# Placement of the output-projection bias load and its residual adds between the slot-attention and self-attention phases

A Trainium2 kernel in Tile, reviewed for correctness before it was run.

## The reference

~~~python
import numpy as np
import jax
import jax.numpy as jnp
def _softmax(x, axis=-1):
    return jax.nn.softmax(x, axis=axis)
def _gelu(x):
    return jax.nn.gelu(x, approximate=True)
def _silu(x):
    return jax.nn.silu(x)
def _sigmoid(x):
    return jax.nn.sigmoid(x)
def _layernorm(x, axis=-1, eps=1e-05):
    m = jnp.mean(x, axis=axis, keepdims=True)
    v = jnp.var(x, axis=axis, keepdims=True)
    return (x - m) / jnp.sqrt(v + eps)
def _scatter_add(tgt, idx, src, axis=0):
    return tgt.at[idx].add(src)
def _segment_sum(src, seg, n):
    return jax.ops.segment_sum(src, seg, n)
kernel_name = 'mk_perceiver_d1_seqx_r2_420c5b'
def setup_inputs(seed: int=0):
    np.random.seed(seed)
    _w = jnp.asarray
    def _rec_inputs():
        import jax
        import jax.numpy as jnp
        _rk = jax.random.key(seed)
        x = -9.806e-05 + 1 * jax.random.normal(jax.random.fold_in(_rk, 1), (8, 64, 512), jnp.float32)
        _lenS = 64 - jax.random.randint(jax.random.fold_in(_rk, 7), (8,), 0, max(1, 64 // 4) + 1, jnp.int32)
        _lenS2 = 1601 - jax.random.randint(jax.random.fold_in(_rk, 8), (8,), 0, max(1, 1601 // 4) + 1, jnp.int32)
        _ctx_1024P = jax.random.normal(jax.random.fold_in(_rk, 11), (8, 16, 512), jnp.float32)
        _ctx_1024c = jax.random.dirichlet(jax.random.fold_in(_rk, 511), 0.3 * jnp.ones((16,), jnp.float32), (8, 1601))
        _ctx_1024t = jnp.einsum('bsk,bkd->bsd', _ctx_1024c, _ctx_1024P)
        _ctx_1024t = _ctx_1024t * jax.lax.rsqrt(jnp.mean(jnp.square(_ctx_1024t)) + 1e-12) * 0.953939
        ctx_1024 = -1.52775e-05 + 0.999936 * (_ctx_1024t + 0.3 * jax.random.normal(jax.random.fold_in(_rk, 611), (8, 1601, 512), jnp.float32))
        return (x, ctx_1024)
    x, ctx_1024 = _rec_inputs()
    def _L0_xattn_setup():
        import jax, jax.numpy as jnp
        import numpy as np
        D = 512
        NUM_ITERS = 3
        EPS = 1e-06
        SCALE = D ** (-0.5)
        def rmsnorm(x, w, eps=EPS):
            return x * jax.lax.rsqrt(jnp.mean(x * x, axis=-1, keepdims=True) + eps) * w
        def gru_cell(x, h, wih, whh, bih, bhh):
            gx = x @ wih.T + bih
            gh = h @ whh.T + bhh
            xr, xz, xn = jnp.split(gx, 3, axis=-1)
            hr, hz, hn = jnp.split(gh, 3, axis=-1)
            r = jax.nn.sigmoid(xr + hr)
            z = jax.nn.sigmoid(xz + hz)
            n = jnp.tanh(xn + r * hn)
            return (1.0 - z) * n + z * h
        key = jax.random.key(seed)
        ks = jax.random.split(key, 8)
        B, K, M, d = (8, 64, 2048, D)
        w_std = d ** (-0.5)
        return {'slots': jax.random.normal(ks[0], (B, K, d), jnp.float32), 'P': jax.random.normal(ks[1], (B, M, d), jnp.float32), 'Wq': jax.random.normal(ks[2], (d, d), jnp.float32) * w_std, 'Wk': jax.random.normal(ks[3], (d, d), jnp.float32) * w_std, 'Wv': jax.random.normal(ks[4], (d, d), jnp.float32) * w_std, 'gru_wih': jax.random.normal(ks[5], (3 * d, d), jnp.float32) * w_std, 'gru_whh': jax.random.normal(ks[6], (3 * d, d), jnp.float32) * w_std, 'gru_bih': jnp.zeros((3 * d,), jnp.float32), 'gru_bhh': jnp.zeros((3 * d,), jnp.float32), 'slot_norm_w': jnp.ones((d,), jnp.float32), 'input_norm_w': jnp.ones((d,), jnp.float32)}
    _L0_xattn_all = _L0_xattn_setup()
    _L0_xattn_in = {k: v for k, v in _L0_xattn_all.items() if k in ('Wq', 'Wk', 'Wv', 'gru_wih', 'gru_whh', 'gru_bih', 'gru_bhh', 'slot_norm_w', 'input_norm_w')}
    del _L0_xattn_all
    def _L0_attn_setup():
        import math
        import jax, jax.numpy as jnp
        import numpy as np
        HEADS = 16
        key = jax.random.key(seed)
        k1, k2, k3, k4, k5 = jax.random.split(key, 5)
        B, S, D = (2, 1024, 512)
        return {'x': jax.random.normal(k1, (B, S, D), dtype=jnp.float32), 'Wqkv': jax.random.normal(k2, (3 * D, D), dtype=jnp.float32) * (1.0 / math.sqrt(D)), 'bqkv': jax.random.normal(k3, (3 * D,), dtype=jnp.float32) * 0.02, 'Wo': jax.random.normal(k4, (D, D), dtype=jnp.float32) * (1.0 / math.sqrt(D)), 'bo': jax.random.normal(k5, (D,), dtype=jnp.float32) * 0.02}
    _L0_attn_all = _L0_attn_setup()
    _L0_attn_in = {k: v for k, v in _L0_attn_all.items() if k in ('Wqkv', 'bqkv', 'Wo', 'bo')}
    del _L0_attn_all
    def _L0_ffn_setup():
        import jax, jax.numpy as jnp
        import numpy as np
        BEST_K = 2
        def _expert(xf, w1, w3, w2):
            return jax.nn.silu(xf @ w1) * (xf @ w3) @ w2
        key = jax.random.key(seed)
        ks = jax.random.split(key, 9)
        E, S_sh, D, H = (8, 2, 512, 256)
        B, S = (2, 1024)
        w = lambda k, shape: jax.random.normal(k, shape, dtype=jnp.float32) * 0.02
        return {'x': jax.random.normal(ks[0], (B, S, D), dtype=jnp.float32), 'router_w': w(ks[1], (D, E)), 'router_b': jnp.zeros((E,), dtype=jnp.float32), 'routed_w1': w(ks[2], (E, D, H)), 'routed_w3': w(ks[3], (E, D, H)), 'routed_w2': w(ks[4], (E, H, D)), 'shared_w1': w(ks[5], (S_sh, D, H)), 'shared_w3': w(ks[6], (S_sh, D, H)), 'shared_w2': w(ks[7], (S_sh, H, D))}
    _L0_ffn_all = _L0_ffn_setup()
    _L0_ffn_in = {k: v for k, v in _L0_ffn_all.items() if k in ('router_w', 'router_b', 'routed_w1', 'routed_w3', 'routed_w2', 'shared_w1', 'shared_w3', 'shared_w2')}
    del _L0_ffn_all
    return {'x': x, 'ctx_1024': ctx_1024, 'L0_xattn_Wq': _L0_xattn_in['Wq'], 'L0_xattn_Wk': _L0_xattn_in['Wk'], 'L0_xattn_Wv': _L0_xattn_in['Wv'], 'L0_xattn_gru_wih': _L0_xattn_in['gru_wih'], 'L0_xattn_gru_whh': _L0_xattn_in['gru_whh'], 'L0_xattn_gru_bih': _L0_xattn_in['gru_bih'], 'L0_xattn_gru_bhh': _L0_xattn_in['gru_bhh'], 'L0_xattn_slot_norm_w': _L0_xattn_in['slot_norm_w'], 'L0_xattn_input_norm_w': _L0_xattn_in['input_norm_w'], 'L0_attn_Wqkv': _L0_attn_in['Wqkv'], 'L0_attn_bqkv': _L0_attn_in['bqkv'], 'L0_attn_Wo': _L0_attn_in['Wo'], 'L0_attn_bo': _L0_attn_in['bo'], 'L0_ffn_router_w': _L0_ffn_in['router_w'], 'L0_ffn_router_b': _L0_ffn_in['router_b'], 'L0_ffn_routed_w1': _L0_ffn_in['routed_w1'], 'L0_ffn_routed_w3': _L0_ffn_in['routed_w3'], 'L0_ffn_routed_w2': _L0_ffn_in['routed_w2'], 'L0_ffn_shared_w1': _L0_ffn_in['shared_w1'], 'L0_ffn_shared_w3': _L0_ffn_in['shared_w3'], 'L0_ffn_shared_w2': _L0_ffn_in['shared_w2']}
def reference(x, ctx_1024, L0_xattn_Wq, L0_xattn_Wk, L0_xattn_Wv, L0_xattn_gru_wih, L0_xattn_gru_whh, L0_xattn_gru_bih, L0_xattn_gru_bhh, L0_xattn_slot_norm_w, L0_xattn_input_norm_w, L0_attn_Wqkv, L0_attn_bqkv, L0_attn_Wo, L0_attn_bo, L0_ffn_router_w, L0_ffn_router_b, L0_ffn_routed_w1, L0_ffn_routed_w3, L0_ffn_routed_w2, L0_ffn_shared_w1, L0_ffn_shared_w3, L0_ffn_shared_w2):
    import jax
    import jax.numpy as jnp
    def _L0_xattn_ref(slots, P, Wq, Wk, Wv, gru_wih, gru_whh, gru_bih, gru_bhh, slot_norm_w, input_norm_w):
        import jax, jax.numpy as jnp
        import numpy as np
        D = 512
        NUM_ITERS = 3
        EPS = 1e-06
        SCALE = D ** (-0.5)
        def rmsnorm(x, w, eps=EPS):
            return x * jax.lax.rsqrt(jnp.mean(x * x, axis=-1, keepdims=True) + eps) * w
        def gru_cell(x, h, wih, whh, bih, bhh):
            gx = x @ wih.T + bih
            gh = h @ whh.T + bhh
            xr, xz, xn = jnp.split(gx, 3, axis=-1)
            hr, hz, hn = jnp.split(gh, 3, axis=-1)
            r = jax.nn.sigmoid(xr + hr)
            z = jax.nn.sigmoid(xz + hz)
            n = jnp.tanh(xn + r * hn)
            return (1.0 - z) * n + z * h
        Pn = rmsnorm(P, input_norm_w)
        k_proj = Pn @ Wk.T
        v_proj = Pn @ Wv.T
        for _ in range(NUM_ITERS):
            sn = rmsnorm(slots, slot_norm_w)
            q_proj = sn @ Wq.T
            scores = jnp.einsum('bkd,bmd->bkm', q_proj, k_proj) * SCALE
            attn = jax.nn.softmax(scores, axis=-2)
            attn = attn / (jnp.sum(attn, axis=-1, keepdims=True) + EPS)
            updates = jnp.einsum('bkm,bmd->bkd', attn, v_proj)
            slots = gru_cell(updates, slots, gru_wih, gru_whh, gru_bih, gru_bhh)
        return slots
    def _L0_attn_ref(x, Wqkv, bqkv, Wo, bo):
        import math
        import jax, jax.numpy as jnp
        import numpy as np
        HEADS = 16
        B, S, D = x.shape
        H = HEADS
        hd = D // H
        qkv = x @ Wqkv.T + bqkv
        qkv = qkv.reshape(B, H, S, 3 * hd)
        q, k, v = jnp.split(qkv, 3, axis=-1)
        scores = jnp.einsum('bhsd,bhtd->bhst', q, k) * (1.0 / math.sqrt(hd))
        attn = jax.nn.softmax(scores, axis=-1)
        vals = jnp.einsum('bhst,bhtd->bhsd', attn, v)
        vals = vals.reshape(B, S, D)
        return vals @ Wo.T + bo
    def _L0_ffn_ref(x, router_w, router_b, routed_w1, routed_w3, routed_w2, shared_w1, shared_w3, shared_w2):
        import jax, jax.numpy as jnp
        import numpy as np
        BEST_K = 2
        def _expert(xf, w1, w3, w2):
            return jax.nn.silu(xf @ w1) * (xf @ w3) @ w2
        B, S, D = x.shape
        T = B * S
        xf = x.reshape(T, D)
        logits = xf @ router_w + router_b
        topk_vals, topk_idx = jax.lax.top_k(logits, BEST_K)
        sparse = jnp.full_like(logits, -jnp.inf)
        sparse = sparse.at[jnp.arange(T)[:, None], topk_idx].set(topk_vals)
        gates = jax.nn.softmax(sparse, axis=-1)
        routed = jax.vmap(_expert, in_axes=(None, 0, 0, 0))(xf, routed_w1, routed_w3, routed_w2)
        routed_out = jnp.einsum('etd,te->td', routed, gates)
        shared_out = jax.vmap(_expert, in_axes=(None, 0, 0, 0))(xf, shared_w1, shared_w3, shared_w2).sum(axis=0)
        return (routed_out + shared_out).reshape(B, S, D)
    x = x + _L0_xattn_ref(_layernorm(x, axis=-1), ctx_1024, L0_xattn_Wq, L0_xattn_Wk, L0_xattn_Wv, L0_xattn_gru_wih, L0_xattn_gru_whh, L0_xattn_gru_bih, L0_xattn_gru_bhh, L0_xattn_slot_norm_w, L0_xattn_input_norm_w)
    x = x + _L0_attn_ref(_layernorm(x, axis=-1), L0_attn_Wqkv, L0_attn_bqkv, L0_attn_Wo, L0_attn_bo)
    x = x + _L0_ffn_ref(_layernorm(x, axis=-1), L0_ffn_router_w, L0_ffn_router_b, L0_ffn_routed_w1, L0_ffn_routed_w3, L0_ffn_routed_w2, L0_ffn_shared_w1, L0_ffn_shared_w3, L0_ffn_shared_w2)
    return x
_drawn_inputs = setup_inputs
def setup_inputs(seed=0):
    import zlib
    import numpy as np
    out = dict(_drawn_inputs(seed))
    spreads = {'L0_xattn_gru_bih': (0.0, 0.1),
     'L0_xattn_gru_bhh': (0.0, 0.1),
     'L0_xattn_slot_norm_w': (1.0, 0.6),
     'L0_xattn_input_norm_w': (1.0, 0.2),
     'L0_ffn_router_b': (0.0, 0.8)}
    factors = {'L0_attn_bqkv': 5.486,
     'L0_attn_bo': 3.748,
     'L0_ffn_router_w': 3.407,
     'L0_ffn_routed_w1': 3.013,
     'L0_ffn_routed_w3': 2.958,
     'L0_ffn_routed_w2': 2.958}
    for name, (base, spread) in spreads.items():
        noise = np.random.default_rng([zlib.crc32(name.encode()), seed]).standard_normal(out[name].shape)
        drawn = base * np.exp(spread * noise) if base else spread * noise
        out[name] = jnp.asarray(drawn.astype(out[name].dtype))
    for name, factor in factors.items():
        out[name] = (out[name] * factor).astype(out[name].dtype)
    return out
~~~

## The kernel before

This version deadlocked:

~~~text
DeadlockException: Deadlock detected!
Tile bo_b_4336 (needed by I-4337, InstDMACopy from kernel.py::87) is waiting for a slot of tag 'tail' of pool 'big' (bufs=2); all of that tag's slots are held by tail_6_3_Y2_4114, tail_7_3_Y2_4117.
If the tiles on a line above must be live at the same time, raise bufs= for their tag or give some of them another tag.
  line 825, in kernel: with tile.TileContext(nc) as tc:
~~~

~~~python
from contextlib import ExitStack
import concourse.bass as bass
import concourse.tile as tile
from concourse import mybir
from concourse.bass import ts
from concourse.masks import make_identity
from concourse._compat import with_exitstack
F32 = mybir.dt.float32
I32 = mybir.dt.int32
AF = mybir.ActivationFunctionType
ALU = mybir.AluOpType
AX = mybir.AxisListType
P = 128
D = 512
DC = D // P
B, S = 8, 64
NPAIR = B * S // P
M = 1601
MT = 12
TAIL = M - MT * P
NMT = MT + 1
ITERS = 3
HEADS, HD = 16, 32
E, E_SH, HF = 8, 2, 256
TOP = 2
NB = (TOP * B * S + E * (P - 1)) // P
RSQRT_SEED = 0x5F3759DF
GROUPS = ((0, 384), (384, 768), (768, 1152), (1152, M))
GW = max(hi - lo for lo, hi in GROUPS)
@with_exitstack
def perceiver_kernel(
    ctx: ExitStack,
    tc: tile.TileContext,
    x, ctxp, wq, wk, wv, wihT, whhT, bih, bhh, snw, inw,
    wqkvT, bqkv, woT, bo,
    rw, rb, w1, w3, w2, sw1, sw3, sw2,
    out,
):
    nc = tc.nc
    const = ctx.enter_context(tc.tile_pool(name="const", bufs=1))
    big = ctx.enter_context(tc.tile_pool(name="big", bufs=1))
    small = ctx.enter_context(tc.tile_pool(name="small", bufs=3))
    ps = ctx.enter_context(tc.tile_pool(name="ps", bufs=4, space=bass.MemoryType.PSUM))
    dram = ctx.enter_context(
        tc.tile_pool(name="dram", bufs=1, space=bass.MemoryType.DRAM)
    )
    phase = ctx.enter_context(ExitStack())
    def phase_pool(name):
        phase.close()
        return phase.enter_context(tc.tile_pool(name=name, bufs=1, reuse_waits="tile"))
    SLOTS = {"w": (7, 2048), "nat": (5, 4 * D), "ctxT": (5, 4 * D)}
    def chunk(name, tag="w"):
        bufs, width = SLOTS[tag]
        return big.tile([P, width], F32, tag=tag, name=name, bufs=bufs)
    def chunk3(name, tag="w", a=DC):
        return chunk(name, tag)[:, :2048].rearrange("p (a f) -> p a f", a=a)
    def bank(name, tag="ring"):
        return ps.tile([P, 512], F32, tag=tag, name=name)
    copies = [0]
    def evacuate(dst, src):
        copies[0] += 1
        if copies[0] % 2:
            nc.vector.tensor_copy(dst, src)
        else:
            nc.scalar.copy(dst, src)
    def rsqrt(dst, v, n, name):
        nc.vector.tensor_scalar(
            dst.bitcast(I32), v.bitcast(I32), 1, None, ALU.logical_shift_right
        )
        nc.vector.tensor_scalar(
            dst.bitcast(I32), dst.bitcast(I32), -1.0, float(RSQRT_SEED), ALU.mult, ALU.add
        )
        t = small.tile([P, 2 * NMT], F32, tag="newton", name=f"newton_{name}")[:, :n]
        for _ in range(3):
            nc.vector.tensor_mul(t, dst, dst)
            nc.vector.scalar_tensor_tensor(t, t, -0.5, v, ALU.mult, ALU.mult)
            nc.vector.scalar_tensor_tensor(dst, t, 1.5, dst, ALU.add, ALU.mult)
    ident = const.tile([P, P], F32, name="ident")
    make_identity(nc, ident)
    def transpose4(src, name, rows=P, tag="ring"):
        pt = bank(f"tr_{name}", tag).rearrange("p (c m) -> p c m", c=DC)
        for c in range(DC):
            nc.tensor.transpose(pt[:, c, :rows], src[:rows, ts(c, P)], ident[:rows, :rows])
        return pt[:, :, :rows]
    xall = const.tile([P, NPAIR, D], F32, name="xall")
    def queue(dst, src):
        return tc.keep_in_program_order(nc.sync.dma_start(dst, src))
    def load_w(src, j, name, eng=None, dst=None):
        t = chunk3(name) if dst is None else dst
        issue = eng if eng is queue else eng.dma_start
        issue(t, src[:, ts(j, 512)].rearrange("(c p) f -> p c f", p=P))
        return t
    wq_s, wk_s = chunk3("wq", "nat"), chunk3("wk", "nat")
    for c in range(DC):
        nc.scalar.dma_start(wq_s[:, c, :], wq[ts(c, P), :])
        nc.sync.dma_start(wk_s[:, c, :], wk[ts(c, P), :])
    snw_s = const.tile([P, DC], F32, name="snw_s")
    inw_s = const.tile([P, DC], F32, name="inw_s")
    with nc.allow_non_contiguous_dma(reason="two short vectors onto partitions"):
        nc.gpsimd.dma_start(snw_s, snw.rearrange("(c p) -> p c", p=P))
        nc.gpsimd.dma_start(inw_s, inw.rearrange("(c p) -> p c", p=P))
    nc.scalar.dma_start(xall, x.rearrange("(t p) d -> p t d", p=P))
    qscale = const.tile([P, DC], F32, name="qscale")
    nc.vector.tensor_scalar_mul(qscale, inw_s, float(D) ** -0.5)
    rw_s = const.tile([P, DC, E], F32, name="rw_s")
    nc.gpsimd.dma_start(rw_s, rw.rearrange("(c p) e -> p c e", p=P))
    rb_b = const.tile([P, E], F32, name="rb_b")
    nc.gpsimd.dma_start(rb_b, rb.partition_broadcast(P))
    ones = const.tile([P, 1], F32, name="ones")
    nc.gpsimd.memset(ones, 1.0)
    def matmul4(dst, lhsT, rhs, start=True, stop=True):
        for c in range(DC):
            nc.tensor.matmul(
                dst, lhsT=lhsT(c), rhs=rhs(c),
                start=start and c == 0, stop=stop and c == DC - 1,
            )
    wqk = chunk3("wqk")
    pw = [bank(f"pwqk_{dc}") for dc in range(DC)]
    for c in range(DC):
        for dc in range(DC):
            nc.tensor.matmul(
                pw[dc], lhsT=wq_s[:, c, ts(dc, P)], rhs=wk_s[:, c, :],
                start=c == 0, stop=c == DC - 1,
            )
    for dc in range(DC):
        nc.vector.tensor_scalar_mul(wqk[:, dc, :], pw[dc], snw_s[:, dc : dc + 1])
    def layernorm(src, name, n=1):
        mv = small.tile([P, NPAIR, 2], F32, tag="mv", name=f"mv_{name}")
        for i in range(n):
            st = small.tile([P, 6], F32, tag="bnst", name=f"bnst_{name}_{i}")
            nc.vector.bn_stats(st, src[:, i, :])
            nc.vector.bn_aggr(mv[:, i, :], st)
        v = small.tile([P, NPAIR], F32, tag="lnv", name=f"lnv_{name}")[:, :n]
        r = small.tile([P, NPAIR], F32, tag="lnr", name=f"lnr_{name}")[:, :n]
        nc.vector.tensor_scalar_add(v, mv[:, :n, 1], 1e-5)
        rsqrt(r, v, n, f"ln_{name}")
        return mv, r
    def normalised(dst, src, mv, r, i):
        nc.vector.tensor_scalar(
            dst, src, mv[:, i, 0:1], r[:, i : i + 1], ALU.subtract, ALU.mult
        )
    mv0, r0 = layernorm(xall, "in", NPAIR)
    kept = [
        [
            dram.tile([P, DC * (hi - lo)], F32, name=f"kept_{b}_{g}")
            for g, (lo, hi) in enumerate(GROUPS)
        ]
        for b in range(B)
    ]
    rms_of, inv_of = {}, {}
    lead = [(t, it) for t in (0, 2) for it in range(ITERS)]
    trail = [(t, it) for t in (1, 3) for it in range(ITERS)]
    stages = [("X", lead[0]), ("Y", lead[0])]
    for n in range(len(trail)):
        both = trail[n : n + 1] + lead[n + 1 : n + 2]
        stages += [("X", u) for u in both] + [("Y", u) for u in both]
    tiles = {}
    held = {"nat": 0, "tail": 0, "ctxT": 0}
    plan = {"nat": [], "tail": [], "ctxT": []}
    BUFS = {"nat": SLOTS["nat"][0], "tail": 2, "ctxT": SLOTS["ctxT"][0]}
    for pos, (half, (t, it)) in enumerate(stages):
        if half == "Y" or it == 0:
            for k in range(3):
                for j in range(2):
                    plan["nat"].append((pos, ("row", half, t, it, j, k)))
            for j in range(2):
                plan["tail"].append((pos, ("row", half, t, it, j, 3)))
        if half == "X":
            for g in range(len(GROUPS)):
                for j in range(2):
                    plan["ctxT"].append((pos, ("col" if it else "made", half, t, it, j, g)))
        if pos == 0:
            plan["nat"] += [(pos, ("w", n)) for n in ("wv", "wih_0", "wih_1", "wih_2")]
    def load(key):
        kind = key[0]
        if kind == "w":
            name = key[1]
            w, j = (wv, 0) if name == "wv" else (wihT, int(name[-1]))
            tiles[key] = load_w(w, j, name, queue, chunk3(name, "nat"))
            return
        half, t, it, j, k = key[1:]
        b, name = 2 * t + j, f"{2 * t + j}_{k}_{half}{it}"
        if kind == "col":
            lo, hi = GROUPS[k]
            ct = chunk(f"pT_{name}", "ctxT")[:, : DC * (hi - lo)]
            queue(ct, kept[b][k])
            tiles[key] = ct.rearrange("p (c m) -> p c m", c=DC)
        elif k < 3:
            c = chunk(f"pn_{name}", "nat").rearrange("p (a f) -> p a f", a=4)
            src = ctxp[b, : MT * P, :].rearrange("(p i) d -> p i d", i=MT)
            queue(c, src[:, 4 * k : 4 * k + 4, :])
            tiles[key] = c
        else:
            tl = big.tile([P, D], F32, tag="tail", name=f"tail_{name}", bufs=BUFS["tail"])
            queue(tl[:TAIL], ctxp[b, MT * P :, :])
            tiles[key] = tl
    def pump():
        while True:
            ready = [
                (q[0][0], tag) for tag, q in plan.items()
                if q and q[0][1][0] != "made" and held[tag] < BUFS[tag]
            ]
            if not ready:
                return
            tag = min(ready)[1]
            held[tag] += 1
            load(plan[tag].pop(0)[1])
    def done(tag, n=1):
        held[tag] -= n
        pump()
    def row_tile(half, t, it, j, i):
        c = tiles[("row", half, t, it, j, i // 4)]
        return c[:, i % 4, :] if i < MT else c[:TAIL]
    def row_used(i):
        if i % 4 == 3:
            done("nat")
        elif i == MT:
            done("tail")
    def prepare(t):
        ss = small.tile([P, NMT, 2], F32, tag="pss", name=f"pss_{t}", bufs=4)
        nc.gpsimd.memset(ss, 0.0)
        for g, (lo, hi) in enumerate(GROUPS):
            for j in range(2):
                b = 2 * t + j
                key = plan["ctxT"].pop(0)[1]
                assert key == ("made", "X", t, 0, j, g)
                held["ctxT"] += 1
                ct = chunk(f"pT_{b}_{g}_a", "ctxT")[:, : DC * (hi - lo)]
                c3 = ct.rearrange("p (c m) -> p c m", c=DC)
                for i in range(lo // P, (hi + P - 1) // P):
                    src = row_tile("X", t, 0, j, i)
                    k = src.shape[0]
                    junk = work.tile([P, D], F32, tag="junk", name=f"junk_{b}_{i}")
                    nc.scalar.activation(
                        junk[:k], src, AF.Square, accum_out=ss[:k, i, j : j + 1]
                    )
                    evacuate(
                        c3[:, :, i * P - lo : i * P - lo + k],
                        transpose4(src, f"p_{b}_{i}", k, "gate"),
                    )
                    row_used(i)
                nc.gpsimd.dma_start(kept[b][g], ct)
                tiles[key] = c3
        v = small.tile([P, NMT, 2], F32, tag="pv", name=f"pv_{t}", bufs=2)
        nc.vector.tensor_scalar(v, ss, 1.0 / D, 1e-6, ALU.mult, ALU.add)
        ri = const.tile([P, NMT, 2], F32, name=f"inv_{t}")
        flat = "p i j -> p (i j)"
        rsqrt(ri.rearrange(flat), v.rearrange(flat), 2 * NMT, f"p_{t}")
        rms = const.tile([P, NMT, 2], F32, name=f"rms_{t}")
        nc.vector.tensor_mul(rms, v, ri)
        inv_of[t], rms_of[t] = ri, rms
    bq_n = const.tile([3 * HEADS, 4, HD], F32, name="bq_n")
    for q in range(4):
        nc.gpsimd.dma_start(bq_n[:, q, :], bqkv.rearrange("(n c) -> n c", c=HD))
    bq_t = const.tile([P, 3 * HEADS], F32, name="bq_t")
    whh_s = [load_w(whhT, j, f"whh_{j}", nc.scalar) for j in range(3)]
    b_i = const.tile([P, 3 * D], F32, name="b_i")
    b_hn = const.tile([P, D], F32, name="b_hn")
    nc.gpsimd.dma_start(b_i, bih.partition_broadcast(P))
    nc.gpsimd.dma_start(b_hn, bhh[2 * D :].partition_broadcast(P))
    work = phase_pool("slot_work")
    b_h = work.tile([P, NMT * P], F32, tag="wide", name="b_h", bufs=3)[:, : 2 * D]
    nc.gpsimd.dma_start(b_h, bhh[: 2 * D].partition_broadcast(P))
    nc.vector.tensor_add(b_i[:, : 2 * D], b_i[:, : 2 * D], b_h)
    slots_of, sT_of = {}, {}
    def attend(t, it):
        n = f"{t}_{it}"
        slots = slots_of[t]
        sT = work.tile([P, DC, P], F32, tag="sT", name=f"sT_{n}", bufs=2)
        nc.vector.tensor_copy(sT, transpose4(slots, f"s_{n}"))
        sT_of[t] = sT
        ss = small.tile([P, 1], F32, tag="sss", name=f"sss_{n}")
        junk = work.tile([P, D], F32, tag="junk", name=f"junk_{n}")
        nc.scalar.activation(junk, slots, AF.Square, accum_out=ss)
        nc.vector.tensor_scalar(ss, ss, 1.0 / D, 1e-6, ALU.mult, ALU.add)
        ri = small.tile([P, 1], F32, tag="sri", name=f"sri_{n}")
        pq = bank(f"pq_{n}")
        matmul4(pq, lambda c: sT[:, c, :], lambda c: wqk[:, c, :])
        q = work.tile([P, D], F32, tag="nat", name=f"q_{n}", bufs=2)
        nc.scalar.copy(q, pq)
        rsqrt(ri, ss, 1, f"s_{n}")
        qT = work.tile([P, DC, P], F32, tag="quT", name=f"qT_{n}", bufs=2)
        nc.vector.tensor_mul(
            qT, transpose4(q, f"q_{n}"), qscale.unsqueeze(2).to_broadcast([P, DC, P])
        )
        raw = work.tile([P, NMT * P], F32, tag="wide", name=f"raw_{n}", bufs=3)
        for g, (lo, hi) in enumerate(GROUPS):
            sc = bank(f"sc_{n}_{g}")[:, : hi - lo]
            cols = [tiles[("col" if it else "made", "X", t, it, j, g)] for j in range(2)]
            for c in range(DC):
                for j in range(2):
                    nc.tensor.matmul(
                        sc[j * S : (j + 1) * S, :],
                        lhsT=qT[:, c, ts(j, S)], rhs=cols[j][:, c, :],
                        start=c == 0, stop=c == DC - 1,
                    )
            done("ctxT", 2)
            nc.scalar.mul(raw[:, lo:hi], sc, ri)
        e = work.tile([P, NMT * P], F32, tag="wide", name=f"e_{n}", bufs=3)
        mx = small.tile([P, 2 * NMT], F32, tag="mx", name=f"mx_{n}")
        sm = small.tile([P, 2 * NMT], F32, tag="sm", name=f"sm_{n}")
        inv = inv_of[t].rearrange("p i j -> p (i j)")
        rms = rms_of[t].rearrange("p i j -> p (i j)")
        part = work.tile([P, P], F32, tag="part", name=f"part_{n}", bufs=2)
        for lo in range(0, NMT, 4):
            hi = min(lo + 4, NMT)
            k = P if lo < MT else TAIL
            pt = bank(f"tr_e_{n}_{lo}")[:k, : (hi - lo) * P]
            for i in range(lo, hi):
                nc.tensor.transpose(pt[:, ts(i - lo, P)], raw[:, i * P : i * P + k], ident)
            r, w = slice(2 * lo, 2 * hi), 2 * (hi - lo)
            def rows3(v):
                return v.rearrange("p (r k) -> p r k", k=S)
            def wide(v):
                return v[:k, r].unsqueeze(2).to_broadcast([k, w, S])
            ee = rows3(e[:k, lo * P : hi * P])
            mxr, smr = mx[:k, r], sm[:k, r]
            nc.vector.reduce_max(mxr, rows3(pt), axis=AX.X)
            nc.vector.tensor_sub(ee, rows3(pt), wide(mx))
            nc.vector.tensor_mul(ee, ee, wide(inv))
            nc.scalar.activation(ee, ee, AF.Exp)
            nc.vector.reduce_sum(smr, ee, axis=AX.X)
            nc.vector.reciprocal(smr, smr)
            nc.vector.tensor_mul(smr, smr, inv[:k, r])
            nc.vector.tensor_mul(ee, ee, wide(sm))
            prod = raw[:k, lo * P : hi * P]
            nc.gpsimd.tensor_mul(rows3(prod), ee, wide(rms))
            if hi - lo > 1:
                nc.gpsimd.tensor_add(prod[:, : 2 * P], prod[:, : 2 * P], prod[:, 2 * P :])
                one = part if lo == 0 else prod[:, :P]
                nc.gpsimd.tensor_add(one, prod[:, :P], prod[:, P : 2 * P])
            if lo:
                nc.gpsimd.tensor_add(part[:k], part[:k], prod[:, :P])
        return e.rearrange("p (i k) -> p i k", k=P), part
    def recur(t, it):
        n = f"{t}_{it}"
        banks = [bank(f"{g}_{n}", "gate") for g in ("pr", "pz", "phn", "pxn")]
        for j, pg in enumerate(banks[:3]):
            matmul4(
                pg, lambda c: sT_of[t][:, c, :], lambda c: whh_s[j][:, c, :], stop=j == 2
            )
        return banks
    def update(t, it, att, banks=None):
        n = f"{t}_{it}"
        e, part = att
        slots = slots_of[t]
        H = D // 2
        pu, rs = bank(f"pu_{n}"), bank(f"rs_{n}")
        for i in range(NMT):
            k = P if i < MT else TAIL
            for j in range(2):
                nc.tensor.matmul(
                    pu[j * S : (j + 1) * S, :],
                    lhsT=e[:k, i, ts(j, S)], rhs=row_tile("Y", t, it, j, i),
                    start=i == 0, stop=i == MT,
                )
                row_used(i)
        tc.keep_in_program_order(
            nc.tensor.matmul(rs[:, :1], lhsT=part, rhs=ones, start=True, stop=True)
        )
        pr, pz, phn, pxn = banks or recur(t, it)
        cs = small.tile([P, 1], F32, tag="cs", name=f"cs_{n}")
        nc.vector.tensor_scalar_add(cs, rs[:, :1], 1e-6)
        nc.vector.reciprocal(cs, cs)
        upd = work.tile([P, D], F32, tag="nat", name=f"upd_{n}", bufs=2)
        nc.vector.tensor_scalar_mul(upd[:, :H], pu[:, :H], cs)
        nc.scalar.mul(upd[:, H:], pu[:, H:], cs)
        uT = work.tile([P, DC, P], F32, tag="quT", name=f"uT_{n}", bufs=2)
        nc.vector.tensor_copy(uT, transpose4(upd, f"u_{n}"))
        for j, pg in enumerate((pr, pz, pxn)):
            matmul4(
                pg, lambda c: uT[:, c, :], lambda c: wvi[j][:, c, :], start=j == 2
            )
        r = work.tile([P, D], F32, tag="r", name=f"r_{n}")
        z = work.tile([P, D], F32, tag="z", name=f"z_{n}")
        new = work.tile([P, D], F32, tag="slots", name=f"slots_{t}_{it + 1}", bufs=4)
        nc.vector.tensor_add(new, phn, b_hn)
        nc.vector.tensor_add(r, pr, b_i[:, :D])
        nc.scalar.activation(r, r, AF.Tanh, scale=0.5)
        nc.vector.tensor_add(z, pz, b_i[:, D : 2 * D])
        nc.scalar.activation(z, z, AF.Tanh, scale=0.5)
        nc.vector.scalar_tensor_tensor(new, r, 1.0, new, ALU.add, ALU.mult)
        nc.vector.scalar_tensor_tensor(r, new, 0.5, pxn, ALU.mult, ALU.add)
        nc.vector.tensor_add(r, r, b_i[:, 2 * D :])
        nc.scalar.activation(r, r, AF.Tanh)
        nc.vector.tensor_sub(new, slots, r)
        nc.vector.scalar_tensor_tensor(new, z, 1.0, new, ALU.add, ALU.mult)
        nc.vector.scalar_tensor_tensor(new, new, 0.5, r, ALU.mult, ALU.add)
        slots_of[t] = new
        if it == ITERS - 1:
            add = nc.vector if (t, it) == trail[-1] else nc.gpsimd
            add.tensor_add(xall[:, t, :], xall[:, t, :], new)
    wvi = []
    def fold_values():
        wv_s = tiles[("w", "wv")]
        for j in range(3):
            wih_s = tiles[("w", f"wih_{j}")]
            t = chunk3(f"wvi_{j}")
            for dc in range(DC):
                pw = bank(f"pwvi_{j}_{dc}", "gate")
                matmul4(pw, lambda c: wv_s[:, c, ts(dc, P)], lambda c: wih_s[:, c, :])
                nc.scalar.mul(t[:, dc, :], pw, inw_s[:, dc : dc + 1])
            done("nat")
            wvi.append(t)
        done("nat")
    held["nat"] = 2
    pump()
    att = {}
    for pos, (half, (t, it)) in enumerate(stages[:-1]):
        if pos == 1:
            fold_values()
        if half == "Y":
            update(t, it, att.pop(t))
            continue
        if it == 0:
            slots_of[t] = work.tile([P, D], F32, tag="slots", name=f"slots_{t}_0", bufs=4)
            normalised(slots_of[t], xall[:, t, :], mv0, r0, t)
            if pos == 0:
                done("nat", 2)
            prepare(t)
        att[t] = attend(t, it)
    NI = 8
    A = 4
    scale = float(HD) ** -0.5
    wqkv_s = [
        load_w(wqkvT, j, f"wqkv_{j}", queue, chunk3(f"wqkv_{j}", "ctxT")) for j in range(3)
    ]
    wo_s = load_w(woT, 0, "wo", queue, chunk3("wo", "ctxT"))
    bo_b = big.tile([P, D], F32, tag="tail", name="bo_b", bufs=BUFS["tail"])
    queue(bo_b, bo.partition_broadcast(P))
    pb = bank("tr_bq")
    nc.tensor.transpose(
        pb[:, : 3 * HEADS], bq_n.rearrange("n q c -> n (q c)"), ident[: 3 * HEADS, : 3 * HEADS]
    )
    nc.vector.tensor_copy(bq_t, pb[:, : 3 * HEADS])
    heads_of, vn_of, psc_of, po_of = {}, {}, {}, {}
    def attn_qkv(t, mv, r, i, tag):
        hx = work.tile([P, D], F32, tag="nat", name=f"ha_{t}", bufs=2)
        normalised(hx, xall[:, t, :], mv, r, i)
        hT = work.tile([P, DC, P], F32, tag="quT", name=f"haT_{t}", bufs=2)
        nc.scalar.copy(hT, transpose4(hx, f"ha_{t}"))
        heads = chunk(f"heads_{t}", tag)
        tr = []
        for j in range(3):
            pp = bank(f"pqkv_{t}_{j}")
            matmul4(pp, lambda c: hT[:, c, :], lambda c: wqkv_s[j][:, c, :])
            blk = work.tile([P, D], F32, tag="slots", name=f"qkvT_{t}_{j}", bufs=4)
            nc.vector.transpose(blk, pp)
            re = heads[:, ts(j, D)].rearrange("p (i g a) -> p i g a", i=NI, a=A)
            bias = bq_t[:, ts(j, HEADS)].unsqueeze(2).unsqueeze(3)
            nc.gpsimd.tensor_add(
                re.rearrange("p i g a -> p g i a"),
                blk.rearrange("p (g i a) -> p g i a", g=HEADS, a=A),
                bias.to_broadcast([P, HEADS, NI, A]),
            )
            tr.append(re.rearrange("p i g a -> p i (g a)"))
        pv = bank(f"pv_{t}").rearrange("p (i c) -> p i c", i=4)
        for ip in range(4):
            nc.tensor.transpose(
                pv[:, ip, :], tr[2][:, 2 * ip : 2 * ip + 2, :].rearrange("p i s -> p (i s)"),
                ident,
            )
        if t % 2 == 0:
            wide = work.tile([P, NMT * P], F32, tag="wide", name=f"vn_{t}", bufs=3)
            vn_of[t], vn_of[t + 1] = (
                wide[:, ts(h, D)].rearrange("p (i c) -> p i c", i=4) for h in range(2)
            )
        nc.scalar.copy(vn_of[t], pv)
        heads_of[t] = tr
        nc.gpsimd.tensor_add(xall[:, t, :], xall[:, t, :], bo_b)
    def attn_scores(tp):
        psc = [
            bank(f"psc_{tp}_{q}", "gate").rearrange("p (i t) -> p i t", t=64) for q in range(4)
        ]
        for h in range(2):
            qT, kT, _ = heads_of[2 * tp + h]
            for i in range(NI):
                for q in range(4):
                    r = slice(q * 32, (q + 1) * 32)
                    nc.tensor.matmul(
                        psc[q][h * 64 : h * 64 + 64, i, :],
                        lhsT=qT[r, i, :], rhs=kT[r, i, :], start=True, stop=True,
                    )
        psc_of[tp] = psc
    def attn_softmax(tp):
        psc = psc_of[tp]
        po = po_of[tp] = [
            bank(f"po_{tp}_{par}").rearrange("p (h s) -> p h s", h=2) for par in range(2)
        ]
        for q in range(4):
            mx = small.tile([P, NI], F32, tag="amx", name=f"amx_{tp}_{q}", bufs=2)
            nc.vector.reduce_max(mx, psc[q], axis=AX.X)
            e = work.tile([P, NI, 64], F32, tag="sT", name=f"ae_{tp}_{q}", bufs=2)
            nc.vector.tensor_sub(e, psc[q], mx.unsqueeze(2).to_broadcast([P, NI, 64]))
            nc.scalar.activation(e, e, AF.Exp, scale=scale)
            sm = small.tile([P, NI], F32, tag="asm", name=f"asm_{tp}_{q}", bufs=2)
            nc.vector.reduce_sum(sm, e, axis=AX.X)
            nc.vector.reciprocal(sm, sm)
            nc.vector.tensor_mul(e, e, sm.unsqueeze(2).to_broadcast([P, NI, 64]))
            pt = bank(f"pat_{tp}_{q}").rearrange("p (i s) -> p i s", i=4)
            for ip in range(4):
                nc.tensor.transpose(
                    pt[:, ip, :],
                    e[:, 2 * ip : 2 * ip + 2, :].rearrange("p i s -> p (i s)"),
                    ident,
                )
            eT = work.tile([P, 4, P], F32, tag="nat", name=f"aeT_{tp}_{q}", bufs=2)
            nc.scalar.copy(eT, pt)
            for ip in range(4):
                for h in range(2):
                    for par in range(2):
                        r = slice(par * 64, par * 64 + 64)
                        nc.tensor.matmul(
                            po[par][q * 32 : q * 32 + 32, h, ts(ip, 64)],
                            lhsT=vn_of[2 * tp + h][r, ip, ts(q, 32)],
                            rhs=eT[r, ip, ts(h, 64)],
                            start=True, stop=True,
                        )
    def attn_out(tp):
        po = po_of[tp]
        for h in range(2):
            t = 2 * tp + h
            oT = work.tile([P, HEADS, 4, 2, A], F32, tag="slots", name=f"oT_{t}", bufs=4)
            for par in range(2):
                copy = (nc.vector.tensor_copy, nc.scalar.copy)[par]
                copy(
                    oT[:, :, :, par, :].rearrange("p g i a -> p i g a"),
                    po[par][:, h, :].rearrange("p (i g a) -> p i g a", i=4, a=A),
                )
            on = work.tile([P, D], F32, tag="nat", name=f"on_{t}", bufs=2)
            nc.vector.transpose(on, oT.rearrange("p g i r a -> p (g i r a)"))
            onT = work.tile([P, DC, P], F32, tag="quT", name=f"onT_{t}", bufs=2)
            nc.scalar.copy(onT, transpose4(on, f"on_{t}"))
            pp = bank(f"pwo_{t}")
            matmul4(pp, lambda c: onT[:, c, :], lambda c: wo_s[:, c, :])
            nc.vector.tensor_add(xall[:, t, :], pp, xall[:, t, :])
    NT = NPAIR * P
    HC = HF // P
    lg = const.tile([P, NPAIR, E], F32, name="lg")
    def load_expert(n, tags, wa, wb, wc, behind=lambda inst: inst):
        up = chunk3(f"up_{n}", tags[0])
        behind(queue(up[:, :, :HF], wa.rearrange("(c p) f -> p c f", p=P)))
        queue(up[:, :, HF:], wb.rearrange("(c p) f -> p c f", p=P))
        dn = chunk(f"dn_{n}", tags[1])[:, : HC * D].rearrange("p (c f) -> p c f", c=HC)
        queue(dn, wc.rearrange("(c p) f -> p c f", p=P))
        return up, dn
    def ffn_norm(tp):
        mv, r = layernorm(xall[:, 2 * tp : 2 * tp + 2, :], f"ffn_{tp}", 2)
        for h in range(2):
            t = 2 * tp + h
            normalised(rows_h[:, t, :], xall[:, t, :], mv, r, h)
            nc.scalar.copy(hT[:, :, ts(t, P)], transpose4(rows_h[:, t, :], f"hf_{t}"))
        for h in range(2):
            t = 2 * tp + h
            pl = bank(f"pl_{t}")
            matmul4(pl[:, :E], lambda c: hT[:, c, ts(t, P)], lambda c: rw_s[:, c, :])
            nc.vector.tensor_add(lg[:, t, :], pl[:, :E], rb_b)
    def gated(dst, th, pa, pb):
        nc.scalar.activation(th, pa, AF.Tanh, scale=0.5)
        nc.vector.scalar_tensor_tensor(th, th, 1.0, pa, ALU.add, ALU.mult)
        nc.vector.scalar_tensor_tensor(dst, th, 0.5, pb, ALU.mult, ALU.mult)
    def shared_half(e, tp, tags, between=lambda: None, last=False):
        up, dn = shared[e]
        n = f"s{e}_{tp}"
        cols = ts(tp, 2 * P)
        g = work.tile([P, D], F32, tag=tags[1], name=f"g_{n}").rearrange(
            "p (c m) -> p c m", c=HC
        )
        for hc in range(HC):
            pab = bank(f"pab_{n}_{hc}")
            pa, pb = pab[:, : 2 * P], pab[:, 2 * P :]
            matmul4(pa, lambda c: up[:, c, ts(hc, P)], lambda c: hT[:, c, cols])
            matmul4(pb, lambda c: up[:, c, ts(HC + hc, P)], lambda c: hT[:, c, cols])
            th = work.tile([P, D], F32, tag=tags[0], name=f"th_{n}_{hc}")[:, : 2 * P]
            gated(g[:, hc, :], th, pa, pb)
        between()
        for h in range(2):
            t = 2 * tp + h
            py = bank(f"py_{n}_{h}")
            for hc in range(HC):
                nc.tensor.matmul(
                    py, lhsT=g[:, hc, ts(h, P)], rhs=dn[:, hc, :],
                    start=hc == 0, stop=hc == HC - 1,
                )
            nc.vector.tensor_add(xall[:, t, :], py, xall[:, t, :])
            if last:
                nc.scalar.dma_start(out[ts(t, P), :], xall[:, t, :])
    mv, r = layernorm(xall[:, :2, :], "att_01", 2)
    attn_qkv(0, mv, r, 0, "w")
    attn_qkv(1, mv, r, 1, "ctxT")
    update(*trail[-1], att.pop(trail[-1][0]))
    attn_scores(0)
    mv, r = layernorm(xall[:, 2:3, :], "att_2")
    attn_qkv(2, mv, r, 0, "nat")
    xbuf = dram.tile([NB * P, D], F32, name="xbuf")
    ybuf = dram.tile([NB * P, D], F32, name="ybuf")
    zeros = work.tile([P, D], F32, tag="junk", name="zeros")
    nc.gpsimd.memset(zeros, 0.0)
    tc.keep_in_program_order(nc.gpsimd.dma_start(
        xbuf.rearrange("(b p) d -> p b d", p=P),
        zeros.unsqueeze(1).to_broadcast([P, NB, D]),
    ))
    hT = chunk3("hT")
    rows_h = chunk3("rows_h")
    shared = [
        load_expert(f"s{e}", ("w", "nat"), sw1[e], sw3[e], sw2[e]) for e in range(E_SH)
    ]
    room = big.tile([P, D], F32, tag="tail", name="room", bufs=BUFS["tail"])
    taken = [0]
    def part_of(*shape):
        n = shape[0] * shape[-1] if len(shape) > 1 else shape[0]
        lo = taken[0]
        taken[0] += n
        v = room[:, lo : lo + n]
        return v.rearrange("p (t e) -> p t e", e=shape[-1]) if len(shape) > 1 else v
    before, every, numbers = part_of(P), part_of(P), part_of(NB)
    rank, base = part_of(NPAIR, E), part_of(NPAIR, E)
    sums = [part_of(E + E) for _ in range(4)]
    nc.gpsimd.memset(room, 0.0)
    nc.gpsimd.memset(before, 1.0)
    nc.gpsimd.affine_select(
        out=before, in_=before, compare_op=ALU.is_ge, fill=0.0, base=-1,
        pattern=[[1, P]], channel_multiplier=-1,
    )
    nc.gpsimd.memset(every, 1.0)
    for n in range(NB):
        nc.gpsimd.memset(numbers[:, n : n + 1], float(n))
    for e in range(E):
        nc.gpsimd.memset(rank[:, :, e : e + 1], float(E - e))
    attn_softmax(0)
    mv, r = layernorm(xall[:, 3:4, :], "att_3")
    attn_qkv(3, mv, r, 0, "nat")
    attn_scores(1)
    attn_out(0)
    attn_softmax(1)
    ffn_norm(0)
    attn_out(1)
    shared_half(0, 0, ("z", "r"))
    ffn_norm(1)
    work = phase_pool("ffn_work")
    def const_tile(shape, name, dtype=F32):
        return work.tile(shape, dtype, tag=name, name=name)
    def e_tile(name):
        return const_tile([P, NPAIR, E], name)
    def row(name, dtype=F32):
        return const_tile([P, NPAIR], name, dtype)
    def wide(v):
        return v.unsqueeze(2).to_broadcast([P, NPAIR, E])
    hot, top = [], []
    left = lg
    for i in range(TOP):
        m = row(f"top{i}")
        nc.vector.reduce_max(m, left, axis=AX.X)
        o = e_tile(f"hot{i}")
        nc.vector.tensor_tensor(o, left, wide(m), ALU.is_equal)
        nc.vector.tensor_mul(o, o, rank)
        first = row(f"first{i}")
        nc.vector.reduce_max(first, o, axis=AX.X)
        nc.vector.tensor_tensor(o, o, wide(first), ALU.is_equal)
        hot.append(o)
        top.append(m)
        if i == 0:
            left = e_tile("left")
            nc.vector.scalar_tensor_tensor(left, o, -3.0e38, lg, ALU.mult, ALU.add)
    picked = e_tile("picked")
    nc.vector.tensor_add(picked, hot[0], hot[1])
    pc = bank("counts")
    flat = "p t e -> p (t e)"
    nc.tensor.matmul(
        pc[:, : NPAIR * E], lhsT=before, rhs=picked.rearrange(flat), start=True, stop=True
    )
    nc.tensor.matmul(
        pc[:, NPAIR * E : 2 * NPAIR * E], lhsT=every, rhs=picked.rearrange(flat),
        start=True, stop=True,
    )
    tot = e_tile("tot")
    nc.vector.tensor_copy(tot.rearrange(flat), pc[:, NPAIR * E : 2 * NPAIR * E])
    for t in range(1, NPAIR):
        nc.vector.tensor_add(base[:, t, :], base[:, t - 1, :], tot[:, t - 1, :])
    count = const_tile([P, E], "count")
    nc.vector.tensor_add(count, base[:, NPAIR - 1, :], tot[:, NPAIR - 1, :])
    blocks = sums[0][:, E:]
    nc.vector.tensor_scalar(blocks, count, 0.0, None, ALU.is_gt)
    for n in range(1, NT // P):
        nc.vector.scalar_tensor_tensor(
            blocks, count, float(n * P), blocks, ALU.is_gt, ALU.add
        )
    for i, shift in enumerate((1, 2, 4)):
        nc.vector.tensor_add(
            sums[i + 1][:, E:], sums[i][:, E:], sums[i][:, E - shift : 2 * E - shift]
        )
    end, begin = sums[3][:, E:], sums[3][:, E - 1 : 2 * E - 1]
    owner = const_tile([P, NB, E], "owner")
    nc.vector.tensor_tensor(
        owner, end.unsqueeze(1).to_broadcast([P, NB, E]),
        numbers.unsqueeze(2).to_broadcast([P, NB, E]), ALU.is_le,
    )
    own = const_tile([P, NB], "own")
    nc.vector.reduce_sum(own, owner, axis=AX.X)
    nc.vector.tensor_scalar(own, own, float(E - 1), None, ALU.min)
    own_i = const_tile([P, NB], "own_i", I32)
    nc.vector.tensor_copy(own_i, own)
    nc.vector.tensor_add(base.rearrange(flat), base.rearrange(flat), pc[:, : NPAIR * E])
    nc.vector.scalar_tensor_tensor(
        base, begin.unsqueeze(1).to_broadcast([P, NPAIR, E]), float(P), base,
        ALU.mult, ALU.add,
    )
    place = []
    for i in range(TOP):
        nc.vector.tensor_mul(hot[i], hot[i], base)
        at = row(f"at{i}")
        nc.vector.reduce_sum(at, hot[i], axis=AX.X)
        at_i = row(f"place{i}", I32)
        nc.vector.tensor_copy(at_i, at)
        place.append(at_i)
    sent = []
    for t in range(NPAIR):
        for i in range(TOP):
            at = bass.IndirectOffsetOnAxis(ap=place[i][:, t : t + 1], axis=0)
            s = nc.gpsimd.indirect_dma_start(
                out=xbuf[:], out_offset=at, in_=rows_h[:, t, :], in_offset=None
            )
            if sent:
                tc.declare_no_dep(s.ins, group="sent", reason="rows of distinct places")
            tc.add_to_no_dep_group("sent", s.ins)
            sent.append(s)
    def behind_sent(inst):
        for s in sent:
            tc.add_manual_dep(
                inst.ins, s.ins.name,
                mybir.DependencyInfo(
                    mybir.DependencyClass.Sync, mybir.DependencyReason.DATA
                ),
                reason="rows of the blocks",
            )
    g1, g2 = row("g1"), row("g2")
    nc.vector.tensor_sub(g2, top[1], top[0])
    nc.scalar.activation(g2, g2, AF.Exp)
    nc.vector.tensor_scalar_add(g1, g2, 1.0)
    nc.vector.reciprocal(g1, g1)
    nc.vector.tensor_mul(g2, g2, g1)
    def combine(t):
        for i, g in enumerate((g1, g2)):
            yb = work.tile([P, D], F32, tag=("yb", "xb")[i], name=f"yb_{t}_{i}", bufs=NPAIR)
            nc.gpsimd.indirect_dma_start(
                out=yb, out_offset=None, in_=ybuf[:],
                in_offset=bass.IndirectOffsetOnAxis(ap=place[i][:, t : t + 1], axis=0),
            )
            nc.vector.scalar_tensor_tensor(
                xall[:, t, :], yb, g[:, t : t + 1], xall[:, t, :], ALU.mult, ALU.add
            )
    def block_up(n):
        xb = work.tile([P, D], F32, tag="xb", name=f"xb_{n}", bufs=4)
        behind_sent(nc.gpsimd.dma_start(xb, xbuf[ts(n, P), :]))
        e = nc.sync.value_load(own_i[0:1, n : n + 1], min_val=0, max_val=E - 1)
        up, dn = load_expert(
            f"b{n}", ("ctxT", ("nat", "w")[n % 2]), *(w[bass.ds(e, 1)].rearrange("o d f -> (o d) f") for w in (w1, w3, w2)),
            *([behind_sent] if n == 2 else []),
        )
        xT = work.tile([P, DC, P], F32, tag="xT", name=f"xT_{n}", bufs=3)
        evacuate(xT, transpose4(xb, f"xb_{n}"))
        pab = bank(f"pab_{n}", "gate")
        matmul4(pab, lambda c: xT[:, c, :], lambda c: up[:, c, :])
        th = work.tile([P, HF], F32, tag="thb", name=f"th_{n}", bufs=2)
        g = work.tile([P, HF], F32, tag="gb", name=f"g_{n}", bufs=2)
        gated(g, th, pab[:, :HF], pab[:, HF:])
        return g, dn
    def block_down(n, g, dn):
        pt = bank(f"tr_g_{n}")[:, :HF].rearrange("p (c m) -> p c m", c=HC)
        for c in range(HC):
            nc.tensor.transpose(pt[:, c, :], g[:, ts(c, P)], ident)
        gT = work.tile([P, HC, P], F32, tag="gT", name=f"gT_{n}", bufs=2)
        nc.vector.tensor_copy(gT, pt)
        py = bank(f"py_{n}", "gate")
        for c in range(HC):
            nc.tensor.matmul(
                py, lhsT=gT[:, c, :], rhs=dn[:, c, :], start=c == 0, stop=c == HC - 1
            )
        y = work.tile([P, D], F32, tag="y", name=f"y_{n}", bufs=3)
        nc.scalar.copy(y, py)
        nc.scalar.dma_start(ybuf[ts(n, P), :], y)
    shared_half(0, 1, ("th", "g"))
    shared_half(1, 0, ("th", "g"))
    up_next = block_up(0)
    for n in range(NB):
        now = up_next
        if n + 1 < NB:
            up_next = block_up(n + 1)
        block_down(n, *now)
    for t in (2, 3, 0, 1):
        combine(t)
        if t < 2:
            nc.scalar.dma_start(out[ts(t, P), :], xall[:, t, :])
    shared_half(1, 1, ("th", "g"), last=True)
def kernel(**inputs):
    import numpy as np
    import concourse.bacc as bacc
    from concourse.bass_utils import run_bass_kernel_spmd as run
    given = {k: np.asarray(v) for k, v in inputs.items()}
    xa = {k[len("L0_xattn_"):]: v for k, v in given.items() if k.startswith("L0_xattn_")}
    at = {k[len("L0_attn_"):]: v for k, v in given.items() if k.startswith("L0_attn_")}
    ff = {k[len("L0_ffn_"):]: v for k, v in given.items() if k.startswith("L0_ffn_")}
    def by_kind(w):
        return np.moveaxis(w.reshape(HEADS, 3, HD, -1), 1, 0).reshape(w.shape)
    arrays = {
        "x": given["x"].reshape(B * S, D),
        "ctxp": given["ctx_1024"],
        "wq": xa["Wq"], "wk": xa["Wk"], "wv": xa["Wv"],
        "wihT": xa["gru_wih"].T, "whhT": xa["gru_whh"].T,
        "bih": xa["gru_bih"], "bhh": xa["gru_bhh"],
        "snw": xa["slot_norm_w"], "inw": xa["input_norm_w"],
        "wqkvT": by_kind(at["Wqkv"]).T, "bqkv": by_kind(at["bqkv"]),
        "woT": at["Wo"].T, "bo": at["bo"],
        "rw": ff["router_w"], "rb": ff["router_b"],
        "w1": ff["routed_w1"], "w3": ff["routed_w3"], "w2": ff["routed_w2"],
        "sw1": ff["shared_w1"], "sw3": ff["shared_w3"], "sw2": ff["shared_w2"],
    }
    arrays = {k: np.ascontiguousarray(v) for k, v in arrays.items()}
    nc = bacc.Bacc("TRN2", target_bir_lowering=False, num_devices=1)
    args = [
        nc.dram_tensor(f"in_{k}", v.shape, mybir.dt.from_np(v.dtype), kind="ExternalInput").ap()
        for k, v in arrays.items()
    ]
    out = nc.dram_tensor("out", (B * S, D), F32, kind="ExternalOutput").ap()
    with tile.TileContext(nc) as tc:
        perceiver_kernel(tc, *args, out)
    r = run(nc, [{f"in_{k}": v for k, v in arrays.items()}], core_ids=[0])
    return np.asarray(r.results[0]["out"]).reshape(B, S, D)
~~~

## The change

The attention output bias `bo_b` is broadcast into one of the two slots of tag `tail`, which the last context rows of the slot-attention phase also use. The change issues that load after the last slot update has been written, so that it takes over a slot which that update has finished with. The bias is then added on GpSimd to the residual rows 0 to 2 in one loop, and to row 3 after its own QKV projection. The arithmetic stays the same, and `attn_out` still finds residual plus bias in `xall`.

~~~diff
--- before.py
+++ after.py
@@ -425,10 +425,8 @@
     wqkv_s = [
         load_w(wqkvT, j, f"wqkv_{j}", queue, chunk3(f"wqkv_{j}", "ctxT")) for j in range(3)
     ]
     wo_s = load_w(woT, 0, "wo", queue, chunk3("wo", "ctxT"))
-    bo_b = big.tile([P, D], F32, tag="tail", name="bo_b", bufs=BUFS["tail"])
-    queue(bo_b, bo.partition_broadcast(P))
     pb = bank("tr_bq")
     nc.tensor.transpose(
         pb[:, : 3 * HEADS], bq_n.rearrange("n q c -> n (q c)"), ident[: 3 * HEADS, : 3 * HEADS]
     )
@@ -466,9 +464,8 @@
                 wide[:, ts(h, D)].rearrange("p (i c) -> p i c", i=4) for h in range(2)
             )
         nc.scalar.copy(vn_of[t], pv)
         heads_of[t] = tr
-        nc.gpsimd.tensor_add(xall[:, t, :], xall[:, t, :], bo_b)
     def attn_scores(tp):
         psc = [
             bank(f"psc_{tp}_{q}", "gate").rearrange("p (i t) -> p i t", t=64) for q in range(4)
         ]
@@ -591,8 +588,12 @@
     update(*trail[-1], att.pop(trail[-1][0]))
     attn_scores(0)
     mv, r = layernorm(xall[:, 2:3, :], "att_2")
     attn_qkv(2, mv, r, 0, "nat")
+    bo_b = big.tile([P, D], F32, tag="tail", name="bo_b", bufs=BUFS["tail"])
+    queue(bo_b, bo.partition_broadcast(P))
+    for t in range(3):
+        nc.gpsimd.tensor_add(xall[:, t, :], xall[:, t, :], bo_b)
     xbuf = dram.tile([NB * P, D], F32, name="xbuf")
     ybuf = dram.tile([NB * P, D], F32, name="ybuf")
     zeros = work.tile([P, D], F32, tag="junk", name="zeros")
     nc.gpsimd.memset(zeros, 0.0)
@@ -629,8 +630,9 @@
         nc.gpsimd.memset(rank[:, :, e : e + 1], float(E - e))
     attn_softmax(0)
     mv, r = layernorm(xall[:, 3:4, :], "att_3")
     attn_qkv(3, mv, r, 0, "nat")
+    nc.gpsimd.tensor_add(xall[:, 3, :], xall[:, 3, :], bo_b)
     attn_scores(1)
     attn_out(0)
     attn_softmax(1)
     ffn_norm(0)
~~~

## The check

The check is the build for the chip, then a run in the instruction-level simulator with its race detector on. The run must end, and the outputs must be finite and agree with the reference within bounds. The ways it can end:

A. it passes
B. a data race: two accesses to the same memory (SBUF, PSUM or DRAM) that nothing orders, a PSUM bank conflict among them
C. a semaphore race: a wait that different increments can meet, or an increment or clear that is not ordered with a wait and can change what the wait sees
D. deadlock or hang: instructions wait on each other for ever, whether the build finds the cycle, the simulator stops, or the run times out
E. NaN or inf turns up in an output or on the way
F. wrong values: finite, but they differ from the reference by more than the check allows
G. a read of memory that was never written or still holds another tile's data, or an access out of bounds
H. the build refuses the kernel: no space, an operand or instruction that the hardware rules do not allow, or a check of the builder such as low-precision accumulation
I. the chip stops the program with an error

## The review, before the run

**Old cycle.** `update(3, 2)` reads six `nat` row chunks through five slots. The sixth load is therefore issued inside the update, by `row_used` → `done("nat")` → `pump()`. All these loads go through `queue`, which keeps program order on sync. `bo_b` stood before that sixth load and waited for a `tail` slot that only the update's `i == MT` matmuls free. The sixth chunk could not pass it.

**New queue order.** The order is now `wqkv_0..2`, `wo`, the sixth `nat` chunk, `bo_b`, then the shared experts.
- `wqkv` and `wo` need four of five `ctxT` slots. `attend(3, 2)`, traced earlier, frees them with its score matmuls.
- The sixth `nat` chunk needs a slot freed by the update's matmuls at `i = 3`, whose inputs are already loaded.
- `bo_b` needs `tail_6_3_Y2` released, and nothing ahead of it now depends on it. The cycle is gone.

**Tag `tail`, two slots.** The order of first writes is `tail_6`, `tail_7`, `bo_b`, `room`. `bo_b` lives until the row 3 add, while `room` lives into routing. That is two live tiles in two slots, and no third follows.

**Other tags after the move.**
- `w` (7): `heads_0` takes the slot of `wqk`. `up_s0`, `up_s1`, `rows_h` and `hT` take slots of `whh`/`wvi`, free after the update.
- `nat` (5): `heads_2`, `dn_s0`, `dn_s1`, `heads_3`, then `dn_b0`. All rows are free by then.
- `ctxT` (5): `wqkv` ×3, `wo`, `heads_1`. Block weights come after the attention.
- `wide` (3): `e_3_2`, `vn_0`, `vn_2` fit once `raw_3_2` is consumed.
- PSUM `ring` (4): `po_0` holds two while `attn_qkv(3)` cycles through the other two. `gate` (4): `psc_0` follows the recurrence banks, and `psc_1` follows `psc_0`.

**Order on `xall`.** Rows 0 and 1 are read by `layernorm(xall[:, :2, :], "att_01", 2)` and `normalised` before the adds. Row 2's norm and QKV also precede the loop `for t in range(3)`. Row 3 is completed by `update(*trail[-1], ...)`, normalised, then biased after `attn_qkv(3, ...)`. `attn_out(0)` and `attn_out(1)` come later, so each row gets the bias exactly once. These are ordinary tile accesses, which Tile orders. `attn_qkv` no longer names `bo_b`, so there is no undefined name.

**Uninitialised reads.** `bo_b` is written on all 128 partitions by the broadcast. `room` is fully cleared by `memset(room, 0.0)`, and its views use 399 of 512 columns. `xbuf` is zeroed before the scatters, so padding rows are finite.

**PSUM groups.** `pu` accumulates two halves in one bank, on partitions 0–63 and 64–127. The Trainium skill's page "PSUM — Partial Sum Buffer" says a start clears bits only for the bank in the quadrants written, so the halves are independent. The recurrence gates each have their own bank.

**Space.** `const` is about 19,040 bytes per partition, `big` 143,360, `small` about 2,720 and `slot_work` 47,616. The sum is about 212,736, against the about 208 KiB that the skill's page "SBUF — State Buffer" leaves after the descriptor scratch. This is tight, but the change adds no tile. `ffn_work` is smaller than `slot_work`, and no `slot_work` tile is used after the phase closes.

**Routing.** `NB` is 15, which bounds the sum of rounded-up expert blocks. The scatters share a no-dependency group but write distinct rows, and block reads carry explicit dependencies through `behind_sent`.

**Least trust.** The sync queue and slot chain after the old stopping point deserves the least trust, because the scheduler never got through it in the previous version. Routing with `declare_no_dep` comes second. Neither count yields a cycle or a missing edge.

Chances: A 82%, B 3%, C 1%, D 6%, E 1%, F 3%, G 1%, H 2%, I 1%.

Forecast: A.

## The result

The version passed the check. It also gave the right result on a Trainium2 chip.

## Why

**The old wait, in code order.** The tool text names `bo_b_4336` as the waiter and `tail_6_3_Y2_4114` and `tail_7_3_Y2_4117` as the holders. The holders' loads come first, issued by `pump()` before the stage loop ends. Then came `wqkv_s`, `wo_s` and the old `bo_b` load. The readers of the two tails come last: `update(*trail[-1], att.pop(trail[-1][0]))` runs after the stage loop, because the loop covers only `stages[:-1]`.

Code order alone would not have stopped it, since other ready work may be reordered. The missing link is the row plan. A Y stage needs six `nat` chunks (three `k`, two `j`), and `nat` has five slots. The sixth is batch 7, chunk 2. It is issued only when `row_used` first reaches `i % 4 == 3` inside that last update.

Its DMA goes through `queue`, which wraps it in `tc.keep_in_program_order`. So did the old `bo_b` load, which stood ahead of it. So `bo_b` waited for the tails, the tails waited for the update's `i == MT` matmuls, those waited for the sixth chunk, and that chunk waited behind `bo_b`. The tool text gives only the first link; the rest is read from the code.

**Why the new order holds.** `queue(bo_b, bo.partition_broadcast(P))` now follows the update and `attn_qkv(2, mv, r, 0, "nat")`. Ahead of it stand four loads into `ctxT`, whose slots `attend(3, 2)` releases earlier in the code, and the sixth chunk. That chunk needs a slot that the `i = 3` matmuls free, and those read chunks issued ahead of it. Nothing ahead of `bo_b` needs `bo_b`. The two versions differ only in where `bo_b` is loaded and added; one deadlocked and the other passed.

**The two `tail` slots.** After the two context tails, only `bo_b` and `room` use the tag. Both may live at once, and two slots suffice. A third tile wanted at the same time would have had to wait for a slot (not run).

**The residual values.** The bias must reach `xall` after the layernorm statistics and `normalised` have read a row tile, and must be there exactly once before `ffn_norm` reads it. Tiles 0 to 2 have been normalised and projected before `for t in range(3):`. Tile 3 has not: `layernorm(xall[:, 3:4, :], "att_3")` comes later. Its add is therefore separate, after `attn_qkv(3, mv, r, 0, "nat")`. Writing `range(NPAIR)` in the loop would have fed biased rows to that layernorm, and dropping the separate add would have left the bias out of tile 3. Either would give finite wrong values (not run).

The adds and the later `nc.vector.tensor_add(xall[:, t, :], pp, xall[:, t, :])` touch the same tile, so Tile orders them across engines.

**What is not settled.** The load and the adds moved together, so no run shows the load move alone. By reading, the GpSimd adds were not in the cycle: the matmuls that free the tails read nothing that those adds write. Taking `bo_b` off the ordered queue might also have cured it; that was not run. A tag of its own would need another 2,048 bytes per partition, and the review's count leaves about 100. How much slack remains in the other tags was not measured.

## On a chip

This version also gave the right result on a Trainium2 chip, which rests on the stated result; how many runs that covers is not shown. A simulator pass alone does not show that the scatters exempted by `tc.declare_no_dep` stay harmless under the chip's DMA timing. In the code that rests on every row having a distinct place, and the skill's page "DMA: Bandwidth & Descriptors" says that a row index repeated in one scatter keeps only one writer's data.

## The review in hindsight

The forecast was right. The deciding step was: "The sixth load is therefore issued inside the update, by `row_used` → `done("nat")` → `pump()`." Counting six chunks against five slots turned the tool's bare line about two held `tail` slots into a full cycle. It also gave a precise test for the new place: do the holders of `bo_b`'s slot still need a load that follows `bo_b` on the queue?

The review then walked the new queue from `wqkv_0..2` to the shared experts and named a releaser for each wait. It also checked that tile 3 is normalised before its bias add, which is a place where a moved residual add can go wrong. Its slot count for `tail` (two live tiles, two slots) holds.

The 6% left on D was fair: the earlier version never got past this point in the build, so everything after it had no run behind it. No real flaw shows in the steps that carried the forecast.

## What to carry to other kernels

When a load on a queue kept in program order waits for a slot, list the loads that follow it on that queue and ask whether the slot's holders need one of them before they can finish. Count the tiles a phase needs against the tag's slots: with one too few, the last load must wait for a slot freed inside the phase, possibly behind a load that was written early as a prefetch. When such a load is moved later, move its uses with it, and check for each row that the add still comes after the reads of the old value and before the later phase that needs the sum.
